# A change to a kernel

A Trainium2 kernel in raw Bass. Each change is traced through the code before it is run; then its result is given, and at the end why.

## The inputs

From the reference program:

~~~python
kernel_name = 'mk_seq_postln_d1_jaxref_r8_489696'
_drawn_inputs = setup_inputs
def setup_inputs(seed: int=0):
    np.random.seed(seed)
    _w = jnp.asarray
    def _L0_attn_setup():
        import jax, jax.numpy as jnp
        import numpy as np
        import math
        D_MODEL = 128
        N_HEADS = 16
        DH = D_MODEL // N_HEADS
        THETA = 10000.0
        def _rope_tables(S):
            inv_freq = 1.0 / THETA ** (jnp.arange(0, DH, 2, dtype=jnp.float32) / DH)
            ang = jnp.arange(S, dtype=jnp.float32)[:, None] * inv_freq[None, :]
            cos = jnp.concatenate([jnp.cos(ang), jnp.cos(ang)], axis=-1)
            sin = jnp.concatenate([jnp.sin(ang), jnp.sin(ang)], axis=-1)
            return (cos, sin)
        def _apply_rope(x, cos, sin):
            x1, x2 = jnp.split(x, 2, axis=-1)
            rot = jnp.concatenate([-x2, x1], axis=-1)
            c = cos[None, :, None, :]
            s = sin[None, :, None, :]
            return x * c + rot * s
        key = jax.random.key(seed)
        k1, k2, k3 = jax.random.split(key, 3)
        x = jax.random.normal(k1, (4, 256, D_MODEL), dtype=jnp.float32)
        qkv = 0.01 * jax.random.normal(k2, (3 * D_MODEL, D_MODEL), dtype=jnp.float32)
        wo = 0.01 * jax.random.normal(k3, (D_MODEL, D_MODEL), dtype=jnp.float32)
        return {'x': x, 'qkv': qkv, 'wo': wo}
    _L0_attn_in = _L0_attn_setup()
    def _L0_ffn_setup():
        import jax, jax.numpy as jnp
        import numpy as np
        DIM = 128
        HIDDEN = 384
        SCALE = 1.0 / 127.0
        def _dequant(w_int, dtype):
            return w_int.astype(dtype) * jnp.asarray(SCALE, dtype)
        key = jax.random.key(seed)
        k_x, k_g, k_u, k_d = jax.random.split(key, 4)
        x = jax.random.normal(k_x, (4, 256, DIM), dtype=jnp.float32)
        w_gate = jax.random.randint(k_g, (HIDDEN, DIM), -127, 128, dtype=jnp.int32)
        w_up = jax.random.randint(k_u, (HIDDEN, DIM), -127, 128, dtype=jnp.int32)
        w_down = jax.random.randint(k_d, (DIM, HIDDEN), -127, 128, dtype=jnp.int32)
        return {'x': x, 'w_gate': w_gate, 'w_up': w_up, 'w_down': w_down}
    _L0_ffn_in = _L0_ffn_setup()
    _d = {'L0_attn_x': _L0_attn_in['x'], 'L0_attn_qkv': _L0_attn_in['qkv'], 'L0_attn_wo': _L0_attn_in['wo'], 'L0_ffn_w_gate': _L0_ffn_in['w_gate'], 'L0_ffn_w_up': _L0_ffn_in['w_up'], 'L0_ffn_w_down': _L0_ffn_in['w_down']}
    _x0 = _d['L0_attn_x']
    _d['L0_attn_x'] = jax.random.normal(jax.random.fold_in(jax.random.key(seed), 1), (2, 1024, 128), dtype=_x0.dtype)
    del _x0
    return _d
def setup_inputs(seed=0):
    import zlib
    import numpy as np
    out = dict(_drawn_inputs(seed))
    spreads = {}
    factors = {'L0_attn_qkv': 8.0, 'L0_attn_wo': 8.0}
    for name, (base, spread) in spreads.items():
        noise = np.random.default_rng([zlib.crc32(name.encode()), seed]).standard_normal(out[name].shape)
        drawn = base * np.exp(spread * noise) if base else spread * noise
        out[name] = jnp.asarray(drawn.astype(out[name].dtype))
    for name, factor in factors.items():
        out[name] = (out[name] * factor).astype(out[name].dtype)
    return out
~~~

## The kernel

This version passes the check below.

~~~python
from contextlib import ExitStack
import concourse.bass as bass
from concourse import mybir
F32 = mybir.dt.float32
BF16 = mybir.dt.bfloat16
I32 = mybir.dt.int32
ALU = mybir.AluOpType
ACT = mybir.ActivationFunctionType
AX_X = mybir.AxisListType.X
P = 128
B, S, D = 2, 1024, 128
HEADS, DH = 16, 8
HID = 384
NHC = HID // P
C = 512
CT = C // P
HALVES = S // C
NCH = B * HALVES
NT = S // P
SCORE_SCALE = float(DH) ** -0.5
DEQUANT = 1.0 / 127.0
EPS = 1e-5
RING = 3
NP = 8
LAG = 4
SETS, GROUPS = 2, 2
PAIRS = HEADS // 2
TERMS = ((0, 1, 2), (3, 4, 5), (6, 7)), ((0, 3, 6), (1, 4, 7), (2, 5))
QBUF = (0, 1, 2, 0)
def group_units(half):
    units = []
    first = half * CT
    for i in range(first):
        for jp in range(2):
            units.append(([(jp, jl, i, 0, C, 0) for jl in range(2)], None, [i] if jp else []))
    for jp in range(2):
        units.append(([(jp, jl, first, 0, C, 0) for jl in range(2)], "first", [first] if jp else []))
    for jp in range(2):
        pieces = []
        for jl in range(2):
            pieces += [(jp, jl, first + 1, 0, 3 * P, P), (jp, jl, first + 3, 3 * P, P, 3 * P)]
        units.append((pieces, "outer", [first + 1, first + 3] if jp else []))
    units.append(([(jp, jl, first + 2, 2 * P * jp, 2 * P, 2 * P) for jp in range(2) for jl in range(2)],
                  "inner", [first + 2]))
    return units
def make_plan():
    def attend(b, half):
        units = group_units(half)
        return [("score", b, half, st, g, n, n == len(units) - 1 and g == 1)
                for st in range(SETS) for g in range(GROUPS) for n in range(len(units))]
    def prepare(c):
        return [("xT", c), ("q", c), ("k", c), ("v", c), ("bound", c)]
    def finish(e):
        return [("oT", e), ("onT", e), ("proj", e), ("norm", e, 0), ("x1T", e), ("gateup", e, 0), ("gateup", e, 1),
                ("gateup", e, 2), ("down", e), ("norm", e, 1)]
    def weave(units, extra, at):
        out, n = [], 0
        for i, u in enumerate(units):
            while n < len(extra) and at[n] <= i:
                out.append(extra[n])
                n += 1
            out.append(u)
        return out + extra[n:]
    plan = [("weights",)] + prepare(0)
    plan += weave(attend(0, 0), prepare(1), [1, 3, 5, 7, 9])
    plan += weave(attend(0, 1), prepare(2) + [("ffnw", 0), ("ffnw", 1)] + finish(0) + prepare(3),
                  [1, 3, 5, 7, 9, 10, 12, 14, 16, 18, 19, 24, 26, 28, 30, 35, 36, 40, 41, 42, 44, 46])
    plan += weave(attend(1, 1), finish(1), [6, 9, 12, 13, 20, 24, 27, 30, 35, 36])
    plan += weave(attend(1, 0), finish(3), [5, 7, 9, 10, 14, 15, 16, 17, 19, 20])
    out, due, seen, block = [], [], 0, 0
    total = sum(it[0] == "score" for it in plan)
    for it in plan:
        out.append(it)
        if it[0] != "score":
            continue
        due.append((seen + LAG, ("pv", seen)))
        if it[6]:
            due.append((seen + LAG + 1, ("outputs", block)))
            block += 1
        while due and (due[0][0] <= seen or seen == total - 1):
            out.append(due.pop(0)[1])
        seen += 1
    return out + finish(2)
def build(nc, x, qkv, wo, w_gate, w_up, w_down, cos_t, sin_t, out, stacks):
    plan = make_plan()
    slotted = [it for it in plan if it[0] in ("weights", "xT", "q", "k", "v", "ffnw", "score", "oT", "onT", "proj", "x1T",
                                              "gateup", "down")]
    scores = [it for it in plan if it[0] == "score"]
    units = {half: group_units(half) for half in range(HALVES)}
    blocks = []
    for it in scores:
        if it[1:4] not in blocks:
            blocks.append(it[1:4])
    finishing = [it[1] for it in plan if it[0] == "proj"]
    qk_items = [it for it in plan if it[0] in ("q", "k")]
    by_act = [it for it in slotted if it[0] in ("weights", "xT", "v", "ffnw", "onT", "x1T", "gateup")
              or (it[0] in ("q", "k") and it[1] > 0)]
    by_dve = [it for it in slotted if it[0] in ("oT", "proj", "down")
              or (it[0] in ("q", "k") and it[1] == 0)]
    diagonal = [it for it in scores if units[it[2]][it[5]][1]]
    with ExitStack() as ctx:
        def sb(name, shape, dt=F32):
            return ctx.enter_context(nc.sbuf_tensor(name, shape, dt))
        def sem(name):
            return ctx.enter_context(nc.semaphore(name))
        slots = [ctx.enter_context(nc.psum_tensor(f"slot{i}", [P, 2, C], F32)) for i in range(RING)]
        o_acc = [ctx.enter_context(nc.psum_tensor(f"o_acc{i}", [P, C], F32)) for i in range(2)]
        ident = sb("ident", [P, P])
        x_sb = sb("x_sb", [P, B * NT, P])
        xT = sb("xT", [P, 2, C])
        w_qkv = sb("w_qkv", [P, 3, P])
        w_o = sb("w_o", [P, P])
        w_ffn_i = sb("w_ffn_i", [P, 3, HID], I32)
        w_ffn = w_ffn_i[:].bitcast(F32)
        wT = sb("wT", [P, 5, P])
        woT = sb("woT", [P, P])
        ffT = sb("ffT", [P, 3, HID])
        cos_sb = sb("cos_sb", [P, S])
        sin_sb = sb("sin_sb", [P, S])
        raw = sb("raw", [P, 2, C])
        qk = sb("qk", [P, 2, C])
        parts = sb("parts", [P, 2, 3, C], BF16)
        qs = sb("qs", [P, 3, PAIRS, C], BF16)
        ks = sb("ks", [P, NCH, PAIRS, C], BF16)
        vs = sb("vs", [P, B * NT, SETS * 4, GROUPS, 32])
        p_sb = sb("p_sb", [P, NP, 2, C])
        o_sb = sb("o_sb", [P, SETS, C])
        den_inv = sb("den_inv", [P, SETS * CT * 4, GROUPS])
        o_rows = sb("o_rows", [P, CT, SETS, 64])
        o_n = sb("o_n", [P, C])
        y = sb("y", [P, 2, CT, P])
        x1T = sb("x1T", [P, C])
        st6 = sb("st6", [P, CT, 6])
        mv = sb("mv", [P, CT, 2])
        minus_half = sb("minus_half", [P, CT])
        ve = sb("ve", [P, CT])
        rstd = sb("rstd", [P, CT])
        gu = sb("gu", [P, 2, 2, C])
        eg = sb("eg", [P, 2, C])
        hT = sb("hT", [P, NHC, C])
        peak = sb("peak", [P, NCH, 2])
        x_loaded = [sem(f"x_loaded{c}") for c in range(NCH)]
        w_qkv_loaded = sem("w_qkv_loaded")
        w_o_loaded = sem("w_o_loaded")
        w_ffn_loaded = sem("w_ffn_loaded")
        rope_loaded = sem("rope_loaded")
        ident_ready = sem("ident_ready")
        vs_preset = sem("vs_preset")
        ffn_dequantised = sem("ffn_dequantised")
        weights_permuted = sem("weights_permuted")
        product_ready = sem("product_ready")
        act_emptied = sem("act_emptied")
        dve_emptied = sem("dve_emptied")
        exp_done = sem("exp_done")
        zeros_masked = sem("zeros_masked")
        causal_masked = sem("causal_masked")
        pv_done = sem("pv_done")
        o_copied = sem("o_copied")
        parts_ready = sem("parts_ready")
        bound_taken = sem("bound_taken")
        stack_written = [sem(f"stack_written{c}") for c in range(NCH)]
        stack_read = [[sem(f"stack_read{c}_{st}") for st in range(SETS)] for c in range(NCH)]
        dve_chain = sem("dve_chain")
        pool_chain = sem("pool_chain")
        stats_ready = sem("stats_ready")
        rows_normalised = sem("rows_normalised")
        hidden_ready = sem("hidden_ready")
        out_written = [sem(f"out_written{i}") for i in range(2)]
        block = ctx.enter_context(nc.Block())
        def number(items, it):
            return items.index(it) + 1
        def slot_of(it):
            return slots[slotted.index(it) % RING]
        def wait_product(eng, it):
            eng.wait_ge(product_ready, number(slotted, it))
        def wait_emptied(eng, it):
            if it[0] == "score":
                eng.wait_ge(zeros_masked, number(scores, it))
            elif it in by_act:
                eng.wait_ge(act_emptied, number(by_act, it))
            else:
                eng.wait_ge(dve_emptied, number(by_dve, it))
        chunk_rows = x.rearrange("b (c t p) d -> (b c) p t d", c=HALVES, p=P)
        out_rows = out.rearrange("b (c t p) d -> (b c) p t d", c=HALVES, p=P)
        def head_columns(ap):
            return ap.rearrange("p (a jl g d) -> p jl d a g", jl=2, g=2, d=DH)
        @block.sync
        def _(sp):
            sp.dma_start(w_qkv[:], qkv.rearrange("(t p) d -> p t d", p=P)).then_inc(w_qkv_loaded, 16)
            sp.dma_start(cos_sb[:], cos_t).then_inc(rope_loaded, 16)
            sp.dma_start(sin_sb[:], sin_t).then_inc(rope_loaded, 16)
            sp.dma_start(x_sb[:, CT:2 * CT, :], chunk_rows[1]).then_inc(x_loaded[1], 16)
            sp.dma_start(w_o[:], wo).then_inc(w_o_loaded, 16)
            for c in range(2, NCH):
                sp.dma_start(x_sb[:, c * CT:(c + 1) * CT, :], chunk_rows[c]).then_inc(x_loaded[c], 16)
            for n, w in enumerate((w_gate, w_up)):
                sp.dma_start(w_ffn_i[:, n, :].rearrange("p (t d) -> p t d", t=NHC),
                             w.rearrange("(t p) d -> p t d", p=P)).then_inc(w_ffn_loaded, 16)
            sp.dma_start(w_ffn_i[:, 2, :], w_down).then_inc(w_ffn_loaded, 16)
            for it in plan:
                if it[0] in ("q", "k"):
                    c, n = it[1], "qk".index(it[0])
                    sp.wait_ge(parts_ready, number(qk_items, it))
                    for part, terms in enumerate(TERMS[n]):
                        step = terms[1] - terms[0]
                        sp.dma_start(stacks[c, n, terms[0]:terms[-1] + 1:step].rearrange("t p s -> p t s"),
                                     parts[:, n, part, :].unsqueeze(1).to_broadcast([P, len(terms), C])
                                     ).then_inc(stack_written[c], 16)
                if it[0] == "v":
                    c = it[1]
                    sp.wait_ge(stack_written[c], 6 * 16)
                    if c == 3:
                        sp.wait_ge(product_ready, number(slotted, [i for i in scores if i[1:3] == (0, 0)][-1]))
                    for st in range(SETS):
                        for n, stack in ((0, qs[:, QBUF[c]]), (1, ks[:, c])):
                            for jl in range(2):
                                src = stacks[c, n, :, 64 * jl:64 * jl + 64, :].rearrange(
                                    "t (d a) s -> t d (a s)", d=DH)[:, :, st * 4 * C:(st + 1) * 4 * C]
                                sp.dma_start(stack[64 * jl:64 * jl + 64, 4 * st:4 * st + 4, :]
                                             .rearrange("p a s -> p (a s)"), src).then_inc(stack_read[c][st], 16)
                if it[0] == "norm" and it[2] == 1:
                    e = finishing.index(it[1])
                    sp.wait_ge(rows_normalised, 2 * e + 2)
                    sp.dma_start(out_rows[it[1]], y[:, e % 2]).then_inc(out_written[e % 2], 16)
            for i in range(2):
                sp.wait_ge(out_written[i], 16 * NCH // 2)
        def rotate_and_split(eng, nce, chain, c, n, first, second):
            half = c % HALVES
            cs = slice(half * C, (half + 1) * C)
            def link(ins):
                chain[0] += 1
                ins.then_inc(chain[1], 1)
                eng.wait_ge(chain[1], chain[0])
            if n == 1 and c == 0:
                eng.wait_ge(parts_ready, 1)
            link(nce.tensor_tensor(raw[:, 0], first, cos_sb[:, cs], ALU.mult))
            last = nce.tensor_tensor(raw[:, 1], second, sin_sb[:, cs], ALU.mult)
            if c == 0:
                last.then_inc(dve_emptied, 1)
                eng.wait_ge(dve_emptied, n + 1)
            else:
                link(last)
            if n == 0 and c > 0:
                eng.wait_ge(bound_taken, c)
            link(nce.tensor_tensor(qk[:, n], raw[:, 0], raw[:, 1], ALU.add))
            if c > 0:
                eng.wait_ge(stack_written[c - 1], 6 * 16)
            link(nce.tensor_copy(parts[:, n, 0], qk[:, n]))
            link(nce.tensor_tensor(raw[:, 0], qk[:, n], parts[:, n, 0], ALU.subtract))
            link(nce.tensor_copy(parts[:, n, 1], raw[:, 0]))
            nce.tensor_tensor(parts[:, n, 2], raw[:, 0], parts[:, n, 1], ALU.subtract).then_inc(parts_ready, 1)
        @block.gpsimd
        def _(pool):
            chain = [0, pool_chain]
            def link(ins):
                chain[0] += 1
                ins.then_inc(pool_chain, 1)
                pool.wait_ge(pool_chain, chain[0])
            link(nc.gpsimd.memset(ident[:], 0.0))
            nc.gpsimd.affine_select(out=ident[:], in_=ident[:], compare_op=ALU.not_equal, fill=1.0, base=0,
                                    pattern=[[-1, P]], channel_multiplier=1).then_inc(ident_ready, 1)
            link(nc.gpsimd.memset(vs[:, 0:CT], 0.0))
            for g in range(GROUPS):
                last = nc.gpsimd.memset(vs[:, 0:CT, :, g, 16 + 8 * g:24 + 8 * g], 1.0)
            last.then_inc(vs_preset, 1)
            link(nc.gpsimd.memset(vs[:, CT:B * NT], 0.0))
            for g in range(GROUPS):
                last = nc.gpsimd.memset(vs[:, CT:B * NT, :, g, 16 + 8 * g:24 + 8 * g], 1.0)
            last.then_inc(vs_preset, 1)
            link(nc.gpsimd.memset(minus_half[:], -0.5))
            pool.wait_ge(w_ffn_loaded, 48)
            nc.gpsimd.tensor_scalar(w_ffn, w_ffn_i[:], DEQUANT, None, ALU.mult).then_inc(ffn_dequantised, 1)
            for it in plan:
                kind = it[0]
                if kind in ("q", "k") and it[1] > 0:
                    pool.wait_ge(act_emptied, number(by_act, it))
                    rotate_and_split(pool, nc.gpsimd, chain, it[1], "qk".index(kind), raw[:, 0], raw[:, 1])
                elif kind == "score" and it in diagonal:
                    u = scores.index(it)
                    blk = p_sb[:, u % NP].rearrange("p a c -> p (a c)")
                    diag = units[it[2]][it[5]][1]
                    views = {"first": [blk.rearrange("p (a c) -> p a c", a=2)[:, :, 0:P]],
                             "outer": [blk.rearrange("p (a c) -> p a c", a=2)[:, :, lo:lo + P] for lo in (0, 3 * P)],
                             "inner": [blk.rearrange("p (a c) -> p a c", a=4)[:, :, 0:P]]}[diag]
                    pool.wait_ge(zeros_masked, u + 1)
                    for view in views:
                        last = nc.gpsimd.affine_select(out=view, in_=view, compare_op=ALU.is_ge, fill=0.0, base=0,
                                                       pattern=[[0, view.shape[1]], [1, P]], channel_multiplier=-1)
                    last.then_inc(causal_masked, 1)
                elif kind == "norm":
                    e, which = finishing.index(it[1]), it[2]
                    n = 2 * e + which
                    rows = y[:, e % 2]
                    pool.wait_ge(stats_ready, n + 1)
                    link(nc.gpsimd.tensor_scalar(ve[:], mv[:, :, 1], EPS, None, ALU.add))
                    link(nc.gpsimd.tensor_tensor(rstd[:], ve[:], minus_half[:], ALU.pow))
                    for t in range(CT):
                        last = nc.gpsimd.tensor_scalar(rows[:, t], rows[:, t], mv[:, t, 0:1], rstd[:, t:t + 1],
                                                       ALU.subtract, ALU.mult)
                    last.then_inc(rows_normalised, 1)
                elif kind == "gateup":
                    e, hc = finishing.index(it[1]), it[2]
                    m = (3 * e + hc) % 2
                    pool.wait_ge(act_emptied, number(by_act, it))
                    link(nc.gpsimd.tensor_scalar(eg[:, m], eg[:, m], 1.0, 0.5, ALU.add, ALU.mult))
                    link(nc.gpsimd.tensor_tensor(gu[:, m, 0], gu[:, m, 0], gu[:, m, 1], ALU.mult))
                    if e:
                        pool.wait_ge(product_ready, number(slotted, ("down", finishing[e - 1])))
                    nc.gpsimd.tensor_tensor(hT[:, hc], gu[:, m, 0], eg[:, m], ALU.mult).then_inc(hidden_ready, 1)
        @block.scalar
        def _(act):
            act.dma_start(x_sb[:, 0:CT, :], chunk_rows[0]).then_inc(x_loaded[0], 16)
            for it in plan:
                kind = it[0]
                if it in by_act:
                    slot = slot_of(it)
                    wait_product(act, it)
                if kind == "weights":
                    nc.scalar.activation(wT[:, 4], slot[:, 1, P:2 * P], ACT.Copy)
                    nc.scalar.activation(woT[:], slot[:, 1, 0:P],
                                         ACT.Copy).then_inc(act_emptied, 1)
                elif kind == "xT":
                    if it[1] >= 2:
                        wait_product(act, ("v", it[1] - 2))
                    nc.scalar.activation(xT[:, it[1] % 2], slot[:, 0], ACT.Copy).then_inc(act_emptied, 1)
                elif kind in ("q", "k") and it[1] > 0:
                    act.wait_ge(parts_ready, number(qk_items, it) - 1)
                    nc.scalar.activation(raw[:].rearrange("p a b -> p (a b)"),
                                         slot[:].rearrange("p a b -> p (a b)"), ACT.Copy).then_inc(act_emptied, 1)
                elif kind == "v":
                    c = it[1]
                    act.wait_ge(vs_preset, 1 if c == 0 else 2)
                    src = slot[:, 0].rearrange("p (t j g d) -> p t j g d", t=CT, g=GROUPS, d=DH)
                    for g in range(GROUPS):
                        last = nc.scalar.activation(vs[:, c * CT:(c + 1) * CT, :, g, 8 * g:8 * g + 8],
                                                    src[:, :, :, g, :], ACT.Copy)
                    last.then_inc(act_emptied, 1)
                elif kind == "ffnw":
                    if it[1] == 0:
                        nc.scalar.activation(ffT[:, 0], slot[:, 0, 0:HID], ACT.Copy)
                        nc.scalar.activation(ffT[:, 1], slot[:, 1, 0:HID], ACT.Copy).then_inc(act_emptied, 1)
                    else:
                        nc.scalar.activation(ffT[:, 2], slot[:, 0, 0:HID], ACT.Copy).then_inc(act_emptied, 1)
                elif kind == "score":
                    u = scores.index(it)
                    wait_product(act, it)
                    if u >= NP:
                        act.wait_ge(pv_done, u - NP + 1)
                    nc.scalar.activation(p_sb[:, u % NP].rearrange("p a c -> p (a c)"),
                                         slot_of(it)[:].rearrange("p a c -> p (a c)"), ACT.Exp,
                                         scale=SCORE_SCALE).then_inc(exp_done, 1)
                elif kind == "outputs":
                    k = it[1]
                    last_unit = max(u for u, i in enumerate(scores) if i[1:4] == blocks[k])
                    act.wait_ge(pv_done, last_unit + 1)
                    if k >= 2:
                        wait_product(act, ("oT", finishing[k // 2 - 1]))
                    nc.scalar.activation(o_sb[:, k % 2], o_acc[k % 2][:], ACT.Copy).then_inc(o_copied, 1)
                elif kind == "onT":
                    e = finishing.index(it[1])
                    if e:
                        wait_product(act, ("proj", finishing[e - 1]))
                    nc.scalar.activation(o_n[:], slot[:, 0], ACT.Copy).then_inc(act_emptied, 1)
                elif kind == "x1T":
                    e = finishing.index(it[1])
                    if e:
                        wait_product(act, ("gateup", finishing[e - 1], 2))
                    nc.scalar.activation(x1T[:], slot[:, 0], ACT.Copy).then_inc(act_emptied, 1)
                elif kind == "gateup":
                    n = 3 * finishing.index(it[1]) + it[2]
                    if n >= 2:
                        act.wait_ge(hidden_ready, n - 1)
                    nc.scalar.activation(eg[:, n % 2], slot[:, 0], ACT.Tanh, scale=0.5)
                    nc.scalar.activation(gu[:, n % 2].rearrange("p a c -> p (a c)"), slot[:].rearrange("p a c -> p (a c)"),
                                         ACT.Copy).then_inc(act_emptied, 1)
        @block.vector
        def _(dve):
            chain = [0, dve_chain]
            def link(ins):
                chain[0] += 1
                ins.then_inc(dve_chain, 1)
                dve.wait_ge(dve_chain, chain[0])
            for it in plan:
                kind = it[0]
                if kind == "weights":
                    wait_product(dve, it)
                    for n in range(2):
                        src = head_columns(slot_of(it)[:, 0, n * P:(n + 1) * P])
                        for twin in range(2):
                            dst = wT[:, 2 * n + twin].rearrange("p (jl d a g) -> p jl d a g", jl=2, d=DH, g=2)
                            for jl in range(2):
                                if twin == 0:
                                    last = nc.vector.tensor_copy(dst[:, jl], src[:, jl])
                                else:
                                    for lo in (0, 4):
                                        last = nc.vector.tensor_copy(dst[:, jl, lo:lo + 4],
                                                                     src[:, jl, 4 - lo:8 - lo])
                    last.then_inc(weights_permuted, 1)
                elif kind in ("q", "k") and it[1] == 0:
                    wait_product(dve, it)
                    dve.wait_ge(rope_loaded, 32)
                    slot = slot_of(it)
                    rotate_and_split(dve, nc.vector, chain, 0, "qk".index(kind), slot[:, 0], slot[:, 1])
                elif kind == "bound":
                    c = it[1]
                    dve.wait_ge(parts_ready, 2 * c + 2)
                    nc.vector.tensor_reduce(peak[:, c], qk[:], AX_X, ALU.max,
                                            apply_absolute_value=True).then_inc(bound_taken, 1)
                elif kind == "score":
                    u = scores.index(it)
                    dve.wait_ge(exp_done, u + 1)
                    e = p_sb[:, u % NP].rearrange("p a c -> p (a c)")
                    nc.vector.scalar_tensor_tensor(out=e, in0=slot_of(it)[:].rearrange("p a c -> p (a c)"),
                                                   scalar=0.0, in1=e, op0=ALU.not_equal,
                                                   op1=ALU.mult).then_inc(zeros_masked, 1)
                elif kind == "oT":
                    e = finishing.index(it[1])
                    wait_product(dve, it)
                    strips = slot_of(it)[:].rearrange("p a (t r) -> p (a t) r", r=32)
                    link(nc.vector.reciprocal(den_inv[:], strips[:, :, 16:32:8]))
                    if e:
                        wait_product(dve, ("onT", finishing[e - 1]))
                    for st in range(SETS):
                        for g in range(GROUPS):
                            mine = strips[:, 4 * CT * st:4 * CT * (st + 1), 8 * g:8 * g + 8]
                            inv = den_inv[:, 4 * CT * st:4 * CT * (st + 1), g:g + 1]
                            last = nc.vector.tensor_tensor(
                                o_rows[:, :, st].rearrange("p t (j g d) -> p t j g d", g=GROUPS, d=DH)[:, :, :, g],
                                mine.rearrange("p (t j) d -> p t j d", j=4),
                                inv.rearrange("p (t j) o -> p t j o", j=4).to_broadcast([P, CT, 4, DH]), ALU.mult)
                    last.then_inc(dve_emptied, 1)
                elif kind in ("proj", "down"):
                    e = finishing.index(it[1])
                    wait_product(dve, it)
                    rows = y[:, e % 2].rearrange("p t d -> p (t d)")
                    if kind == "proj":
                        dve.wait_ge(x_loaded[it[1]], 16)
                        if e >= 2:
                            dve.wait_ge(out_written[e % 2], 16 * (e // 2))
                    other = x_sb[:, it[1] * CT:(it[1] + 1) * CT, :].rearrange("p t d -> p (t d)")
                    nc.vector.tensor_tensor(rows, slot_of(it)[:, 0], other if kind == "proj" else rows,
                                            ALU.add).then_inc(dve_emptied, 1)
                elif kind == "norm":
                    e, which = finishing.index(it[1]), it[2]
                    dve.wait_ge(dve_emptied, number(by_dve, (("proj", "down")[which], it[1])))
                    if 2 * e + which:
                        dve.wait_ge(rows_normalised, 2 * e + which)
                    for t in range(CT):
                        last = nc.vector.bn_stats(st6[:, t], y[:, e % 2, t])
                    link(last)
                    for t in range(CT):
                        last = nc.vector.bn_aggr(mv[:, t], st6[:, t])
                    last.then_inc(stats_ready, 1)
        @block.tensor
        def _(pe):
            def mm(o, lhsT, rhs, start=True, stop=True, **kw):
                return nc.tensor.matmul(o, lhsT, rhs, start=start, stop=stop, **kw)
            for it in plan:
                kind = it[0]
                if it in slotted:
                    slot = slot_of(it)
                    n = slotted.index(it) - RING
                    if n >= 0:
                        wait_emptied(pe, slotted[n])
                if kind == "weights":
                    pe.wait_ge(ident_ready, 1)
                    pe.wait_ge(w_qkv_loaded, 16)
                    for n in range(3):
                        where = slot[:, 0, n * P:(n + 1) * P] if n < 2 else slot[:, 1, P:2 * P]
                        nc.tensor.transpose(where, w_qkv[:, n], ident[:])
                    pe.wait_ge(w_o_loaded, 16)
                    last = nc.tensor.transpose(slot[:, 1, 0:P], w_o[:], ident[:])
                elif kind == "xT":
                    c = it[1]
                    pe.wait_ge(x_loaded[c], 16)
                    for t in range(CT):
                        last = nc.tensor.transpose(slot[:, 0, t * P:(t + 1) * P], x_sb[:, c * CT + t], ident[:])
                elif kind in ("q", "k"):
                    c, n = it[1], "qk".index(kind)
                    pe.wait_ge(weights_permuted, 1)
                    pe.wait_ge(act_emptied, number(by_act, ("xT", c)))
                    for twin in range(2):
                        last = mm(slot[:, twin], wT[:, 2 * n + twin], xT[:, c % 2])
                elif kind == "v":
                    c = it[1]
                    for t in range(CT):
                        last = mm(slot[:, 0, t * P:(t + 1) * P], xT[:, c % 2, t * P:(t + 1) * P], wT[:, 4])
                elif kind == "ffnw":
                    pe.wait_ge(ffn_dequantised, 1)
                    for bank, w in enumerate(((0, 1), (2,))[it[1]]):
                        for hc in range(NHC):
                            last = nc.tensor.transpose(slot[:, bank, hc * P:(hc + 1) * P],
                                                       w_ffn[:, w, hc * P:(hc + 1) * P], ident[:])
                elif kind == "score":
                    _, b, half, st, g, n, _ = it
                    q_c = b * HALVES + half
                    pe.wait_ge(stack_read[q_c][st], 4 * 16)
                    for jp, jl, i, col, width, first in units[half][n][0]:
                        pair = 4 * st + 2 * jp + g
                        k_c, k_t = b * HALVES + i // CT, i % CT
                        rows = slice(64 * jl, 64 * jl + 64)
                        last = mm(slot[:, jl, col:col + width], ks[rows, k_c, pair, k_t * P:(k_t + 1) * P],
                                  qs[rows, QBUF[q_c], pair, first:first + width])
                elif kind == "pv":
                    u = it[1]
                    _, b, half, st, g, n, block_ends = scores[u]
                    k = blocks.index((b, half, st))
                    pieces, diag, done = units[half][n]
                    if not done:
                        continue
                    if diag:
                        pe.wait_ge(causal_masked, number(diagonal, scores[u]))
                    else:
                        pe.wait_ge(zeros_masked, u + 1)
                    if g == 0 and done[0] == 0:
                        pe.wait_ge(act_emptied, number(by_act, ("v", b * HALVES + half)))
                        if k >= 2:
                            pe.wait_ge(o_copied, k - 1)
                    held = [(u + m, piece) for m in range(-1 if diag != "inner" else 0, 1)
                            for piece in units[half][n + m][0]]
                    for tile in done:
                        for v, (jp, jl, i, col, width, first) in held:
                            if i != tile:
                                continue
                            j = 2 * jp + jl
                            last = mm(o_acc[k % 2][32 * j:32 * j + 32, first:first + width],
                                      vs[:, b * NT + i, 4 * st + j, g, :],
                                      p_sb[:, v % NP, jl, col:col + width],
                                      start=(g == 0 and i == 0), stop=(block_ends and jp == 1 and jl == 1),
                                      skip_group_check=True)
                    last.then_inc(pv_done, 1 if diag == "inner" else 2)
                elif kind == "oT":
                    e = finishing.index(it[1])
                    pe.wait_ge(o_copied, 2 * e + 2)
                    for st in range(SETS):
                        for t in range(CT):
                            last = nc.tensor.transpose(slot[:, st, t * P:(t + 1) * P],
                                                       o_sb[:, st, t * P:(t + 1) * P], ident[:])
                elif kind == "onT":
                    pe.wait_ge(dve_emptied, number(by_dve, ("oT", it[1])))
                    for t in range(CT):
                        last = nc.tensor.transpose(slot[:, 0, t * P:(t + 1) * P], o_rows[:, t].rearrange("p a r -> p (a r)"), ident[:])
                elif kind == "proj":
                    pe.wait_ge(act_emptied, number(by_act, ("onT", it[1])))
                    for t in range(CT):
                        last = mm(slot[:, 0, t * P:(t + 1) * P], o_n[:, t * P:(t + 1) * P], woT[:])
                elif kind == "x1T":
                    e = finishing.index(it[1])
                    pe.wait_ge(rows_normalised, 2 * e + 1)
                    for t in range(CT):
                        last = nc.tensor.transpose(slot[:, 0, t * P:(t + 1) * P], y[:, e % 2, t], ident[:])
                elif kind == "gateup":
                    pe.wait_ge(act_emptied, number(by_act, ("x1T", it[1])))
                    for w in range(2):
                        last = mm(slot[:, w], ffT[:, w, it[2] * P:(it[2] + 1) * P], x1T[:])
                elif kind == "down":
                    e = finishing.index(it[1])
                    pe.wait_ge(hidden_ready, 3 * e + 3)
                    for t in range(CT):
                        for hc in range(NHC):
                            last = mm(slot[:, 0, t * P:(t + 1) * P], hT[:, hc, t * P:(t + 1) * P],
                                      ffT[:, 2, hc * P:(hc + 1) * P], start=(hc == 0), stop=(hc == NHC - 1))
                if it in slotted:
                    last.then_inc(product_ready, 1)
_INS = ["L0_attn_x", "L0_attn_qkv", "L0_attn_wo", "L0_ffn_w_gate", "L0_ffn_w_up", "L0_ffn_w_down"]
def rope_tables():
    import numpy as np
    inv = (1.0 / np.float32(10000.0) ** (np.arange(0, DH, 2, dtype=np.float32) / np.float32(DH))).astype(np.float32)
    ang = np.arange(S, dtype=np.float32)[:, None] * inv[None, :]
    d = (np.arange(P) // PAIRS) % DH
    cos = np.cos(ang).astype(np.float32).T[d % (DH // 2)]
    sin = np.sin(ang).astype(np.float32).T[d % (DH // 2)]
    sin = np.where((d < DH // 2)[:, None], -sin, sin).astype(np.float32)
    return np.ascontiguousarray(cos), np.ascontiguousarray(sin)
def kernel(**inputs):
    import numpy as _np
    import concourse.bacc as _bacc
    from concourse import mybir as _mybir
    from concourse.bass_utils import run_bass_kernel_spmd as _run
    nc = _bacc.Bacc("TRN2", target_bir_lowering=False, num_devices=1)
    arrays, args = {}, []
    cos, sin = rope_tables()
    for name, a in [(n, inputs[n]) for n in _INS] + [("cos", cos), ("sin", sin)]:
        a = _np.ascontiguousarray(a)
        arrays[f"in_{name}_dram"] = a
        args.append(nc.dram_tensor(f"in_{name}_dram", a.shape, _mybir.dt.from_np(a.dtype), kind="ExternalInput").ap())
    args.append(nc.dram_tensor("out_0_dram", (B, S, D), F32, kind="ExternalOutput").ap())
    args.append(nc.dram_tensor("stacks_dram", (NCH, 2, 8, P, C), BF16, kind="Internal").ap())
    build(nc, *args)
    r = _run(nc, [arrays], core_ids=[0])
    return r.results[0]["out_0_dram"]
~~~

## The check

Each version is built for the chip and then run in the instruction-level simulator with its race detector on. The run must end, and the outputs must be finite and agree with the reference within bounds. A version can fail by a data race, a semaphore race, a deadlock, NaN or inf, wrong values, a read of memory that it has not written, or a refusal by the build. The simulator fills memory that was never written with NaN and refuses most reads of bytes that still belong to an earlier tile.

## Change 1, to the kernel above

~~~diff
--- before.py
+++ after.py
@@ -21,8 +21,8 @@
 DEQUANT = 1.0 / 127.0
 EPS = 1e-5
 RING = 3
-NP = 8
-LAG = 4
+NP = 9
+LAG = 6
 SETS, GROUPS = 2, 2
 PAIRS = HEADS // 2
 TERMS = ((0, 1, 2), (3, 4, 5), (6, 7)), ((0, 3, 6), (1, 4, 7), (2, 5))
~~~

### Trace

1. The diff has one hunk with two constants.
   - `NP = 8` becomes `NP = 9`. This touches `p_sb`'s shape, every `u % NP` and `v % NP`, and the ACT wait `pv_done, u - NP + 1`.
   - `LAG = 4` becomes `LAG = 6`. This moves the `("pv", seen)` and `("outputs", block)` items inside `plan`, and so the program order of PE and ACT. PSUM tensors and semaphore names are untouched.

2. Does the larger `p_sb` fit? Bytes per partition:
   - `ident` to `w_o`: 512+8192+4096+1536+512 = 14848.
   - `w_ffn_i`, `wT`, `woT`, `ffT`: 4608+2560+512+4608, giving 27136.
   - `cos_sb`, `sin_sb`, `raw`, `qk`: 16384, giving 43520.
   - `parts` 6144, `qs` 24576, `ks` 32768, `vs` 32768: 139776.
   - `p_sb` 9·4096 = 36864: 176640.
   - `o_sb` 4096, `den_inv` 256, `o_rows` 2048, `o_n` 2048, `y` 4096, `x1T` 2048: 191232.
   - The small statistics and `peak`, 208: 191440.
   - `gu` 8192, `eg` 4096, `hT` 6144: 209872.

   The Trainium skill's SBUF page gives 224 − 16, about 208 KiB usable. About 3 KiB remains, so space holds.

3. Is a `p_sb` buffer reused before its reader ends? Exp u writes buffer u % 9 after `act.wait_ge(pv_done, u - NP + 1)`. For u = 9 the value is 1, and pv of unit 1 raises the count by 2 for units 0 and 1. Buffer 0 is then free. A held pair u−1, u sits in two different buffers, since 9 exceeds 2. DVE and Pool reach the buffer after `exp_done` and `zeros_masked`. Overwriting is ordered.

4. Can exp u wait on a pv that PE issues too late? At worst it needs pv(u−8), which is emitted after score u−2. That lies before score u in the plan, so this wait closes by plan order.

5. The number of scores fixes where the rest lands. `group_units(0)` has 2+2+1 = 5 units, so `attend(0, 0)` gives 5·4 = 20 scores, 0..19. `group_units(1)` has 8+2+2+1 = 13, so `attend(0, 1)` gives 52, 20..71. `attend(1, 1)` gives 72..123 and `attend(1, 0)` gives 124..143. Blocks 0 to 5 end at scores 9, 19, 45, 71, 97, 123.

6. Does each `oT` still come after the `outputs` it needs? PE has `pe.wait_ge(o_copied, 2 * e + 2)`, so `oT` of e needs blocks 2e and 2e+1 copied. The copy is placed by `due.append((seen + LAG + 1, ("outputs", block)))`. For e = 0, block 1 ends at 19, so `outputs` 1 follows score 19+7 = 26. `oT` of chunk 0 stands at position 14 of `attend(0, 1)`, before score 34. That one is in order.

7. For e = 1, `finish(1)` is woven at `[6, 9, 12, ...]` into `attend(1, 1)`. The `at[n] <= i` test at i = 6 puts `("oT", 1)` just before score 72+6 = 78. Block 3 ends at 71, so `("outputs", 3)` is due at 71+6+1 = 78 and is emitted after score 78. The plan reads: score 77, pv 71, oT 1, score 78, outputs 3. With LAG 4 the due value was 76, ahead of `oT`; the order has flipped.

8. Does the flip stop the engines?
   - PE reaches `oT` and waits for `o_copied` ≥ 4. Only `outputs` 0, 1 and 2 have run, so the value is 3.
   - ACT is the sole engine that raises `o_copied`. In its own stream it meets score 78 before `outputs` 3, and does `wait_product(act, it)` for score 78.
   - The matmuls of score 78 follow `oT` in PE's stream, so `product_ready` cannot reach that number.
   - PE waits on ACT and ACT waits on PE. The Trainium skill's overview page says each engine has its own instruction stream and engines meet only through semaphores, so neither can step past its wait.

9. Another place of the same kind: `finish(3)` has position 5 in `attend(1, 0)`, so `oT` stands before score 129, while `outputs` 5 is due at 123+7 = 130. The same inversion would arise there if the run reached it. The final `finish(2)` follows everything, and the last `due` flush at `seen == total - 1` precedes it, so that one closes.

10. Is anything met earlier? `o_acc` reuse waits for `o_copied, k - 1`; for k = 2 the first pv falls after score 26, while `outputs` 0 follows score 16. The `qs` overwrite for chunk 3 waits on the product of the last score of (0, 0). Both hold under the longer lag. The space margin is a small risk; the cycle at `oT` of chunk 1 occurs on every schedule. The forecast is a deadlock between PE and ACT around score 78.

Verdict before the run: it deadlocks (chance of passing: 2 in 100).

### Result

The version deadlocked.

~~~text
DeadlockException: Deadlock detected!
simulate(): machine quiescent with 34 timeline(s) still parked — deadlock:
  core 0 I-134: parked on SemWait { wait: SyncWait { sync_type: semaphore, id: 137, ant_name: Some("rows_normalised"), wait_mode: sem_ge_imm, wait_value: Some(4), wait_reg: None }, receive_overhead_ns: 0 }
  core 0 I-1410: parked on SemWait { wait: SyncWait { sync_type: semaphore, id: 112, ant_name: Some("product_ready"), wait_mode: sem_ge_imm, wait_value: Some(106), wait_reg: None }, receive_overhead_ns: 7 }
  core 0 I-2406: parked on SemWait { wait: SyncWait { sync_type: semaphore, id: 119, ant_name: Some("o_copied"), wait_mode: sem_ge_imm, wait_value: Some(4), wait_reg: None }, receive_overhead_ns: 29 }
[cut]
~~~

## Trying a fix

Steps 7 and 8 found this: `o_copied` 4 is PE's wait in `oT` of chunk 1. `product_ready` 106 is that `oT`'s own product, and `rows_normalised` 4 is SP's later wait. `oT` must follow `outputs` 3, and for step 9's twin `outputs` 5, with both constants kept.

~~~diff
--- before.py
+++ after.py
@@ -66,6 +66,6 @@
     plan += weave(attend(0, 1), prepare(2) + [("ffnw", 0), ("ffnw", 1)] + finish(0) + prepare(3),
                   [1, 3, 5, 7, 9, 10, 12, 14, 16, 18, 19, 24, 26, 28, 30, 35, 36, 40, 41, 42, 44, 46])
-    plan += weave(attend(1, 1), finish(1), [6, 9, 12, 13, 20, 24, 27, 30, 35, 36])
-    plan += weave(attend(1, 0), finish(3), [5, 7, 9, 10, 14, 15, 16, 17, 19, 20])
+    plan += weave(attend(1, 1), finish(1), [7, 9, 12, 13, 20, 24, 27, 30, 35, 36])
+    plan += weave(attend(1, 0), finish(3), [7, 8, 9, 10, 14, 15, 16, 17, 19, 20])
     out, due, seen, block = [], [], 0, 0
     total = sum(it[0] == "score" for it in plan)
~~~

`oT` of chunk 1 now stands before score 79, after `outputs` 3 behind score 78; `oT` of chunk 3 stands before score 131, after `outputs` 5 behind score 130. `onT` moves to position 8, so the list stays ordered. Slot and count numbers are derived from `plan` and follow. `outputs` 4 and 6 still come after the `oT` they wait for. SBUF keeps about 3 KiB free. A hidden fault behind the first deadlock is a small risk. Chance of passing: 94 in 100.

The patched version passed the check.

The run confirms that both `oT` placements, with `NP = 9` and `LAG = 6` kept, end without deadlock and with right outputs; the patched version was not run on a chip. The patch cures the fault. It gives up one score of earliness for `oT` of chunk 1 and two for chunk 3. The move of `onT` of chunk 3 from 7 to 8 was not needed for the order of the list: 7, 7 is ordered too. Neither of the two changed lines was run alone.

## Why change 1 failed

The rule comes from the code: `("oT", e)` must not stand before the `outputs` of its two blocks in `plan` with a score, or any other item whose PE work ACT waits for by then, between them, because PE and ACT each execute their items in that order and only ACT's `outputs` item raises `o_copied`. Before the change `LAG = 4` protected both places: `outputs` 3 was due at 76 and `outputs` 5 at 128. A chip would hang as well: the Trainium skill's debugging page names unsatisfiable semaphore waits as a cause of hangs.

The trace in hindsight. Steps 7 and 8 decided it.

One detail of step 10 is imprecise: "for k = 2 the first pv falls after score 26". The `pv` item of score 20 has an empty `done` and is skipped. The first that issues matmuls is that of score 21, placed after score 27. The `o_acc` conclusion stands.

The byte total of 209872 in step 2 recounts correctly, and the patched version keeps `NP = 9` and passed, which settles the space doubt. The second inversion in step 9 is real in the failing code (due 130, `oT` before score 129) but was not reached. The patched version lacks it, since `oT` of chunk 3 now stands before score 131.

To carry over. When a lag constant shifts items in a woven plan whose other positions are fixed, recompute where each delayed producer lands against every fixed consumer, and check whether its engine must first pass a wait that the consumer blocks.
